# A change to a kernel

A Trainium2 kernel in raw Bass. Each change is traced through the code before it is run; then its result is given, and at the end why.

## The kernel

This version passes the check below. Parts that the changes do not touch are left out, as marked.

~~~python
from contextlib import ExitStack
import concourse.bass as bass
from concourse import mybir
from concourse.alu_op_type import AluOpType as ALU
# ... lines 5 to 10 stand in the diff
BATCH = 4
QUERIES = 128
CTX = 2048
DIM = 512
KT = DIM // P
EPS = 1e-5
HEADS = 16
DHEAD = 64
# ... lines 19 to 31 left out
LHEADS = 16
LD = DIM // LHEADS
# ... lines 34 to 40 stand in the diff
def wait(eng, sem, value):
    if isinstance(value, int) and value <= 0:
        return
    eng.wait_ge(sem, value)
def context_rows(nc, ctx, d, keep):
    def sb(name, shape, dt=F32):
        return ctx.enter_context(nc.sbuf_tensor(name, shape, dt))
    def sem(name):
        return ctx.enter_context(nc.semaphore(name))
# ... lines 50 to 95 left out
        tr = nc.tensor.transpose(r["ps_tr"][:, k, :], r["row_in"][:, slot, k * P:(k + 1) * P], r["ident"][:])
# ... lines 97 to 110 left out
    cols = slice(slot * P, (slot + 1) * P)
# ... lines 112 to 119 left out
        def sb(name, shape, dt=F32):
            return ctx.enter_context(nc.sbuf_tensor(name, shape, dt))
        def sem(name):
            return ctx.enter_context(nc.semaphore(name))
# ... lines 124 to 133 left out
        ones = sb("ones", [P, ROW_TILES, HEADS, 1])
# ... lines 135 to 140 left out
        raw_landed = [sem(f"a_raw_landed{i}") for i in range(2)]
        raw_hi = sem("a_raw_hi")
        raw_lo = sem("a_raw_lo")
        const_ready = sem("a_const_ready")
# ... lines 145 to 163 left out
        block = ctx.enter_context(nc.Block())
# ... lines 165 to 240 left out
            def link(ins):
                chain[0] += 1
                ins.then_inc(dve_step, 1)
                dve.wait_ge(dve_step, chain[0])
# ... lines 245 to 292 left out
        def _(pe):
            pe.wait_ge(const_ready, 4)
            for b in range(BATCH):
                pe.wait_ge(norm_ready, BATCH + b + 1)
                for t in range(KT):
                    tr = nc.tensor.transpose(ps[:, b, t * P:(t + 1) * P], x_in[:, b, t * P:(t + 1) * P], keep["ident"][:])
                tr.then_inc(tr_ready, 1)
            pe.wait_ge(lat_ready, BATCH)
            pe.wait_ge(wq_landed, 16)
            for m in range(PAIRS):
                if m >= 7:
                    pe.wait_ge(q_lo, m - 6)
                for t in range(KT):
                    mm = nc.tensor.matmul(ps[:, q_bank(m), :], wq[:, t, m * P:(m + 1) * P], lat_t[:, t, :],
                                          start=(t == 0), stop=(t == KT - 1))
                mm.then_inc(q_ready, 1)
                if m < ROW_TILES:
                    transpose_row_tile(nc, rows, pe, m, m)
def attend(nc, d, keep, rows):
    with ExitStack() as ctx:
        def sb(name, shape, dt=F32):
            return ctx.enter_context(nc.sbuf_tensor(name, shape, dt))
        def psum(name, shape):
            return ctx.enter_context(nc.psum_tensor(name, shape, F32))
        def sem(name):
            return ctx.enter_context(nc.semaphore(name))
# ... lines 319 to 370 left out
        def run(eng, step):
            for t in range(STEPS):
                step(0, t)
            with eng.Fori(0, BATCH - 1) as b:
                for t in range(STEPS, STEPS + BSTEPS):
                    step(b, t)
            for t in range(STEPS, BSTEPS + VALUE_LAG + 2):
                step(BATCH - 1, t)
# ... lines 379 to 398 left out
        block = ctx.enter_context(nc.Block())
# ... lines 400 to 424 left out
                                     rows["source"][b * ROWS_OF_BATCH + tile]).then_inc(rows["row_landed"][slot], 16)
# ... lines 426 to 625 left out
        def _(pe):
# ... lines 627 to 679 left out
            def weigh(b, pair):
                if exists(b, pair):
# ... lines 682 to 687 left out
                    for j in range(2):
                        wait(pe, p_lo_ready, b * (2 * BSTEPS) + (2 * pair + j + 1))
                        for i in range(ROW_TILES):
# ... lines 691 to 695 left out
                            mm = nc.tensor.matmul(sums[:, j, :], v_hi[:, i, 2 * m + j, :], p_parts[:, 1, j, cols],
# ... lines 697 to 711 left out
def mix(nc, d, keep):
    with ExitStack() as ctx:
        def sb(name, shape, dt=F32):
            return ctx.enter_context(nc.sbuf_tensor(name, shape, dt))
        def sem(name):
            return ctx.enter_context(nc.semaphore(name))
        x3, xt_hi, xt_lo = (keep[n] for n in ("x3", "xt_hi", "xt_lo"))
        ident, wo, routed = keep["ident"], keep["wo"], keep["routed"]
# ... lines 720 to 723 left out
        x_res = sb("x_res", [P, BATCH, DIM])
        qkv_hi = [keep["gate_hi"]] + [sb(f"qkv_hi{j}", [P, KT, DIM], F32R)[:] for j in (1, 2)]
        qkv_lo = [keep["gate_lo"]] + [sb(f"qkv_lo{j}", [P, KT, DIM], F32R)[:] for j in (1, 2)]
# ... lines 727 to 733 stand in the diff
        var_eps = sb("c_var_eps", [P, BATCH])
        rstd = sb("c_rstd", [P, BATCH])
# ... lines 736 to 750 left out
        qkv_landed = [sem(f"c_qkv_landed{j}") for j in range(3)]
        qkv_hi_ready = sem("c_qkv_hi_ready")
        qkv_lo_ready = sem("c_qkv_lo_ready")
        proj_landed = sem("c_proj_landed")
        const_ready = sem("c_const_ready")
        attn_turned = sem("c_attn_turned")
        attn_t_ready = [sem(f"c_attn_t_ready{i}") for i in range(2)]
        wo_done = sem("c_wo_done")
# ... lines 759 to 783 left out
        def tiles(name):
            return d[name].rearrange("(t p) n -> p t n", p=P)
        products = [(0, 0), (0, 1), (0, 2), (1, 0), (1, 1), (1, 2), (2, 0), (2, 1), (3, 0), (3, 1), (2, 2), (3, 2)]
        until_keys = {i: n + 1 for n, (i, j) in enumerate(products) if j == 1}
        block = ctx.enter_context(nc.Block())
        @block.sync
        def _(sp):
            sp.dma_start(late[:], d["attn_scratch"][2]).then_inc(late_landed, 16)
            sp.dma_start(x_res[:], d["x"].rearrange("b n d -> n b d")).then_inc(x_landed, 16)
            sp.dma_start(bo, rows_of("bo", DIM)).then_inc(small_landed, 16)
            sp.dma_start(qkv_b[:], rows_of("qkv_b", 3 * DIM)).then_inc(small_landed, 16)
# ... lines 795 to 805 stand in the diff
            nc.gpsimd.memset(half[:], 0.5).then_inc(const_ready, 1)
            for e in range(EXPERTS):
                number = nc.gpsimd.memset(keep["numbers"][:, e:e + 1], float(e))
            number.then_inc(const_ready, 1)
            pool.wait_ge(const_ready, 3)
# ... lines 811 to 816 stand in the diff
                                        ALU.pow).then_inc(rstd_ready, 1)
            for i, b in enumerate(batch_of):
                powers(i, b)
            for i, b in enumerate(batch_of):
                pool.wait_ge(sums_ready, i + 1)
                nc.gpsimd.tensor_tensor(norms[:, b, :], sums[:, b, :], half[:, b, :], ALU.pow).then_inc(roots_ready, 1)
            for b in range(BATCH):
                powers(BATCH + b, b)
        @block.scalar
        def _(act):
# ... lines 827 to 840 stand in the diff
            for i, b in enumerate(batch_of):
                act.wait_ge(qkv_ready, until_keys[i])
                nc.scalar.activation(squares[b], qkv[:, b, 0:2 * DIM], ACT.Square).then_inc(squares_ready, 1)
# ... lines 844 to 851 left out
            for b in range(BATCH):
                act.wait_ge(x_turned, BATCH + b + 1)
                cols = slice(b * P, (b + 1) * P)
# ... lines 855 to 857 left out
        def _(dve):
            chain = [0]
            def link(ins):
                chain[0] += 1
                ins.then_inc(dve_step, 1)
                dve.wait_ge(dve_step, chain[0])
            def variance(source, b):
                link(nc.vector.bn_stats(stats[:, b, :], source[:, b, :]))
                link(nc.vector.bn_aggr(mean_var[:, b, :], stats[:, b, :]))
                nc.vector.tensor_scalar(var_eps[:, b:b + 1], mean_var[:, b, 1:2], EPS, None, ALU.add).then_inc(var_ready, 1)
            def normalise(source, n, b):
                dve.wait_ge(rstd_ready, n + 1)
# ... lines 870 to 878 stand in the diff
                                      ps[:, 2 * i, :].rearrange("p (t n) -> p t n", n=P)).then_inc(attn_t_ready[0], 1)
            dve.wait_ge(x_landed, 16)
            dve.wait_ge(small_landed, 16 * 4)
            for b in range(BATCH):
                add = nc.vector.tensor_tensor(x_res[:, b, :], x_res[:, b, :], bo, ALU.add)
            link(add)
            def rows_low(i):
                b = batch_of[i]
                cols = slice(b * P, (b + 1) * P)
                dve.wait_ge(hi_ready, i + 1)
                nc.vector.tensor_tensor(xt_lo[:, :, cols], ps[:, 4 + b, :].rearrange("p (t n) -> p t n", n=P),
                                        xt_hi[:, :, cols].bitcast(F32), ALU.subtract).then_inc(lo_ready, 1)
            for i, b in enumerate(batch_of):
                dve.wait_ge(wo_done, i + 1)
                link(nc.vector.tensor_tensor(x_res[:, b, :], ps[:, b, :], x_res[:, b, :], ALU.add))
# ... lines 894 to 900 stand in the diff
                rows_low(i)
            def unit(i):
# ... lines 903 to 908 left out
                nc.vector.tensor_tensor(heads, heads, scale, ALU.mult).then_inc(unit_ready, 1)
            for n, (i, j) in enumerate(products):
                b = batch_of[i]
                dve.wait_ge(qkv_done, n + 1)
                nc.vector.tensor_tensor(qkv[:, b, j * DIM:(j + 1) * DIM], ps[:, n % 8, :],
                                        qkv_b[:, j * DIM:(j + 1) * DIM], ALU.add).then_inc(qkv_ready, 1)
                if j == 1:
                    dve.wait_ge(squares_ready, i + 1)
                    nc.vector.tensor_reduce(sums[:, b, :], squares[b].rearrange("p (h e) -> p h e", e=LD), AX_X,
                                            ALU.add).then_inc(sums_ready, 1)
# ... lines 919 to 927 left out
            for b in range(BATCH):
                add = nc.vector.tensor_tensor(x_res[:, b, :], x_res[:, b, :], proj_b, ALU.add)
# ... lines 930 to 948 left out
        def _(pe):
            def turn(out_bank, source, done):
                for t in range(KT):
                    tr = nc.tensor.transpose(ps[:, out_bank, t * P:(t + 1) * P], source[:, t * P:(t + 1) * P], ident[:])
                tr.then_inc(done, 1)
# ... lines 954 to 985 left out
            for i, b in enumerate(batch_of):
                pe.wait_ge(unit_ready, i + 1)
                turn(4 + b, qkv[:, b, 0:DIM], q_turned)
                for g in range(KT):
                    k = qkv[:, b, DIM + g * P:DIM + (g + 1) * P]
                    v = qkv[:, b, 2 * DIM + g * P:2 * DIM + (g + 1) * P]
                    mm = nc.tensor.matmul(ps[:, b, g * P:(g + 1) * P], k, v, start=True, stop=True)
                mm.then_inc(kv_done, 1)
            for i, b in enumerate(batch_of):
                pe.wait_ge(kv_ready, i + 1)
                pe.wait_ge(q_t_ready, i + 1)
                for g in range(KT):
                    mm = nc.tensor.matmul(ps[:, b, g * P:(g + 1) * P], kv[:, g, b * P:(b + 1) * P],
# ... lines 999 to 1001 left out
            for b in range(BATCH):
                pe.wait_ge(out_t_ready, b + 2 if b < BATCH - 1 else BATCH)
                for t in range(KT):
                    mm = nc.tensor.matmul(ps[:, 4 + b, :], out_t[:, t, b * P:(b + 1) * P], proj_w[:, t, :],
                                          start=(t == 0), stop=(t == KT - 1))
                mm.then_inc(proj_done, 1)
# ... lines 1008 to 1010 left out
            for b in range(BATCH):
                pe.wait_ge(x_t_ready, b + 1)
                for t in range(KT):
                    mm = nc.tensor.matmul(ps[:, 4, b * EXPERTS:(b + 1) * EXPERTS], x_t[:, t, b * P:(b + 1) * P],
                                          router_w[:, t, :], start=(t == 0), stop=(t == KT - 1))
            mm.then_inc(logits_done, 1)
def experts(nc, d, keep):
    with ExitStack() as ctx:
        def sb(name, shape, dt=F32):
# ... lines 1020 to 1097 stand in the diff
            def link(ins):
# ... lines 1099 to 1195 stand in the diff
            return ctx.enter_context(nc.sbuf_tensor(name, shape, dt))
        def sem(name):
            return ctx.enter_context(nc.semaphore(name))
        keep = {"ident": sb("ident", [P, P]), "minus_half": sb("minus_half", [P, 8])}
# ... lines 1200 to 1224 left out
        keep["x3"] = sb("x3", [P, BATCH, DIM])
        keep["xt_hi"] = sb("xt_hi", [P, KT, TOKENS], F32R)
# ... lines 1227 to 1237 stand in the diff
    import numpy as np
    import concourse.bacc as bacc
    from concourse.bass_utils import run_bass_kernel_spmd
# ... lines 1241 to 1246 stand in the diff
        "x": a["x"],
        "ctx": a["ctx_1024"],
# ... lines 1249 to 1257 left out
        "wo": a["L0_xattn_Wo"],
        "bo": a["L0_xattn_bo"],
        "qkv_w": a["L0_attn_qkv_w"],
        "qkv_b": a["L0_attn_qkv_b"],
# ... lines 1262 to 1270 stand in the diff
    for name, value in arrays.items():
        value = np.ascontiguousarray(value)
        feed[f"in_{name}"] = value
        d[name] = nc.dram_tensor(f"in_{name}", value.shape, mybir.dt.from_np(value.dtype), kind="ExternalInput").ap()
# ... lines 1275 to 1278 left out
~~~

## The check

Each version is built for the chip and then run in the instruction-level simulator with its race detector on. The run must end, and the outputs must be finite and agree with the reference within bounds. A version can fail by a data race, a semaphore race, a deadlock, NaN or inf, wrong values, a read of memory that it has not written, or a refusal by the build. The simulator fills memory that was never written with NaN and refuses most reads of bytes that still belong to an earlier tile. The race detector takes semaphore waits and drains, with what follows from them, as order. Queue order serves between TensorE's matmuls and transposes, except in the row-tile case below; on another engine it does not order a compute instruction's write after an earlier compute instruction's read, whatever the distance. It also counts as data races, when nothing orders them, two engines on one PSUM bank and 32-partition quadrant, reads included; two matmuls from different row tiles of one tiling mode into one bank and quadrant; and two Pool instructions in which different Q7 cores both read or both write the same 16 partitions, the cores being counted from each operand's start partition. A wait on an engine's compute instruction covers its earlier compute instructions. Most reads of SBUF or PSUM bytes last written under another tensor's name are refused, padding included.

## Change 1, to the kernel above

~~~diff
--- before.py
+++ after.py
@@ -5,6 +5,7 @@
 F32 = mybir.dt.float32
 F32R = mybir.dt.float32r
 U32 = mybir.dt.uint32
+I32 = mybir.dt.int32
 ACT = mybir.ActivationFunctionType
 AX_X = mybir.AxisListType.X
 P = 128
@@ -34,7 +35,8 @@
 NORM_EPS = 1e-12
 GROUP = P // LD
 EXPERTS = 8
-ALL_EXPERTS = EXPERTS + 1
+EXTRAS = 7
+BLOCKS = EXPERTS + EXTRAS
 GATE, UP, DOWN = range(3)
 WEIGHTS = ("gate", "up", "down")
 TOKENS = BATCH * QUERIES
@@ -727,7 +729,8 @@
         qkv_b = sb("qkv_b", [P, 3 * DIM])
         proj_w = sb("proj_w", [P, KT, DIM])
         router_w = sb("router_w", [P, KT, EXPERTS])
-        x_norm = sb("x_norm", [P, BATCH, DIM])
+        x_norm = keep["x_norm"]
+        zeros = keep["zeros"]
         qkv = sb("qkv", [P, BATCH, 3 * DIM])
         stats = sb("c_stats", [P, BATCH, 6])
         mean_var = sb("c_mean_var", [P, BATCH, 2])
@@ -795,11 +798,17 @@
             sp.dma_start(proj_b, rows_of("proj_b", DIM)).then_inc(small_landed, 16)
             sp.dma_start(router_w[:], tiles("router_w")).then_inc(small_landed, 16)
             for j in range(3):
-                sp.dma_start(keep["raw"][j][:], tiles("qkv_w")[:, :, j * DIM:(j + 1) * DIM]).then_inc(qkv_landed[j], 16)
+                sp.dma_start(keep["split_raw"][j], tiles("qkv_w")[:, :, j * DIM:(j + 1) * DIM]).then_inc(qkv_landed[j], 16)
             sp.dma_start(proj_w[:], tiles("proj_w")).then_inc(proj_landed, 16)
             for w in (GATE, UP, DOWN):
                 sp.wait_ge(qkv_lo_ready, w + 1)
-                sp.dma_start(keep["raw"][w][:], d[WEIGHTS[w]][0].rearrange("(t p) n -> p t n", p=P)).then_inc(keep["raw_landed"][w], 16)
+                sp.dma_start(keep["split_raw"][w], d[WEIGHTS[w]][0]).then_inc(keep["split_landed"][w], 16)
+            sp.wait_ge(wo_done, BATCH)
+            sp.dma_start(keep["split_raw"][3], d["gate"][1]).then_inc(keep["split_landed"][3], 16)
+            sp.dma_start(keep["down_room"], d["down"][1]).then_inc(keep["down_landed"][0], 16)
+            sp.wait_ge(const_ready, 3 + GROUP + 1)
+            sp.dma_start(d["row_scratch"].rearrange("(j p) n -> p j n", p=P),
+                         zeros[:].unsqueeze(1).to_broadcast([P, BLOCKS, DIM])).then_inc(keep["rows_zeroed"], 16)
         @block.gpsimd
         def _(pool):
             nc.gpsimd.memset(block_mask[:], 0.0).then_inc(const_ready, 1)
@@ -811,6 +820,17 @@
             for g in range(GROUP):
                 nc.gpsimd.memset(block_mask[g * LD:(g + 1) * LD, g * LD:(g + 1) * LD], 1.0).then_inc(const_ready, 1)
                 pool.wait_ge(const_ready, 3 + g + 1)
+            nc.gpsimd.memset(zeros[:], 0.0).then_inc(const_ready, 1)
+            for e in range(EXPERTS):
+                nc.gpsimd.memset(keep["starts"][:, e:e + 1], float(e * P))
+                nc.gpsimd.memset(keep["extra_at"][:, e:e + 1], float((EXPERTS - 1 - e) * P))
+            for s in range(EXTRAS):
+                nc.gpsimd.memset(keep["slots"][:, s:s + 1], float(s))
+            nc.gpsimd.memset(keep["all_ones"][:], 1.0)
+            nc.gpsimd.memset(keep["below"][:], 1.0).then_inc(const_ready, 1)
+            pool.wait_ge(const_ready, 3 + GROUP + 2)
+            nc.gpsimd.affine_select(out=keep["below"][:], in_=keep["below"][:], compare_op=ALU.is_gt, fill=0.0,
+                                    base=0, pattern=[[1, P]], channel_multiplier=-1).then_inc(const_ready, 1)
             def powers(n, b):
                 pool.wait_ge(var_ready, n + 1)
                 nc.gpsimd.tensor_tensor(rstd[:, b:b + 1], var_eps[:, b:b + 1], keep["minus_half"][:, 0:1],
@@ -827,14 +847,14 @@
             def turned(out, bank, done):
                 nc.scalar.activation(out, ps[:, bank, :].rearrange("p (t n) -> p t n", n=P), ACT.Copy).then_inc(done, 1)
             def split_high(w):
-                act.wait_ge(keep["raw_landed"][w], 16)
-                nc.scalar.activation(keep["gate_hi"], keep["raw"][w][:], ACT.Copy).then_inc(keep["raw_hi"][w], 1)
+                act.wait_ge(keep["split_landed"][w], 16)
+                nc.scalar.activation(keep["gate_hi"], keep["split_raw"][w], ACT.Copy).then_inc(keep["split_hi"], 1)
             for i, b in enumerate(batch_of):
                 act.wait_ge(attn_turned, 2 * i + 2)
                 turned(attn_t[:, KT:2 * KT, b * P:(b + 1) * P], 2 * i + 1, attn_t_ready[1])
             for j in range(3):
                 act.wait_ge(qkv_landed[j], 16)
-                nc.scalar.activation(qkv_hi[j], keep["raw"][j][:], ACT.Copy).then_inc(qkv_hi_ready, 1)
+                nc.scalar.activation(qkv_hi[j], keep["split_raw"][j], ACT.Copy).then_inc(qkv_hi_ready, 1)
             for i, b in enumerate(batch_of):
                 act.wait_ge(x_turned, i + 1)
                 turned(xt_hi[:, :, b * P:(b + 1) * P], 4 + b, hi_ready)
@@ -870,9 +890,9 @@
                 nc.vector.tensor_scalar(x_norm[:, b, :], source[:, b, :], mean_var[:, b, 0:1],
                                         rstd[:, b:b + 1], ALU.subtract, ALU.mult).then_inc(norm_ready, 1)
             def split_low(w):
-                dve.wait_ge(keep["raw_hi"][w], 1)
-                nc.vector.tensor_tensor(keep["gate_lo"], keep["raw"][w][:], keep["gate_hi"].bitcast(F32),
-                                        ALU.subtract).then_inc(keep["raw_lo"][w], 1)
+                dve.wait_ge(keep["split_hi"], 1)
+                nc.vector.tensor_tensor(keep["gate_lo"], keep["split_raw"][w], keep["gate_hi"].bitcast(F32),
+                                        ALU.subtract).then_inc(keep["split_lo"], 1)
             for i, b in enumerate(batch_of):
                 dve.wait_ge(attn_turned, 2 * i + 1)
                 nc.vector.tensor_copy(attn_t[:, 0:KT, b * P:(b + 1) * P],
@@ -894,7 +914,7 @@
                 variance(x_res, b)
                 if i < 3:
                     dve.wait_ge(qkv_hi_ready, i + 1)
-                    nc.vector.tensor_tensor(qkv_lo[i], keep["raw"][i][:], qkv_hi[i].bitcast(F32),
+                    nc.vector.tensor_tensor(qkv_lo[i], keep["split_raw"][i], qkv_hi[i].bitcast(F32),
                                             ALU.subtract).then_inc(qkv_lo_ready, 1)
                 normalise(x_res, i, b)
             for i in range(BATCH):
@@ -1020,78 +1040,187 @@
             return ctx.enter_context(nc.sbuf_tensor(name, shape, dt))
         def sem(name):
             return ctx.enter_context(nc.semaphore(name))
-        x3, xt_hi, xt_lo, routed = (keep[n] for n in ("x3", "xt_hi", "xt_lo", "routed"))
-        raw = keep["raw"]
-        w_hi = [keep["gate_hi"]] + [sb(f"{n}_hi", [P, KT, DIM], F32R)[:] for n in ("up", "down")]
-        w_lo = [keep["gate_lo"]] + [sb(f"{n}_lo", [P, KT, DIM], F32R)[:] for n in ("up", "down")]
+        x3, xt_hi, xt_lo, routed, x_norm = (keep[n] for n in ("x3", "xt_hi", "xt_lo", "routed", "x_norm"))
+        numbers, slots, starts, extra_at, below, ones = (keep[n] for n in ("numbers", "slots", "starts", "extra_at", "below", "all_ones"))
+        raw, down = keep["split_raw"], [keep["down_room"]] + [sb(f"down{i}", [P, KT, DIM])[:] for i in range(2)]
+        w_hi = [keep["gate_hi"]] + [sb(f"w_hi{i}", [P, KT, DIM], F32R)[:] for i in range(1, 4)]
+        w_lo = [keep["gate_lo"]] + [sb(f"w_lo{i}", [P, KT, DIM], F32R)[:] for i in range(1, 4)]
         silu = sb("silu", [P, 2, TOKENS])
         hidden = sb("hidden", [P, 2, TOKENS])
         h_hi = sb("h_hi", [P, KT, TOKENS], F32R)
         h_lo = sb("h_lo", [P, KT, TOKENS], F32R)
         y = sb("y", [P, BATCH, DIM])
+        rows = keep["attn_early"].rearrange("p a (t n) -> p (a t) n", n=DIM)
+        rt_hi = sb("rt_hi", [P, 2, KT, P], F32R)
+        rt_lo = sb("rt_lo", [P, 2, KT, P], F32R)
+        ht = sb("ht", [P, 2, KT, P])
+        y_out = keep["attn_last"].rearrange("p (a n) -> p a n", n=DIM)
         total = sb("total", [P, BATCH])
         top = sb("top", [P, BATCH, 8])
         top_at = sb("top_at", [P, BATCH, 8], U32)
         top_atf = sb("top_atf", [P, BATCH, 8])
-        share = sb("share", [P, 2, BATCH, EXPERTS])
-        weight = sb("weight", [P, BATCH])
+        chosen = sb("chosen", [P, 2, BATCH, EXPERTS])
+        before = sb("before", [P, BATCH + 1, EXPERTS])
+        both = sb("both", [P, BATCH, EXPERTS])
+        extra = sb("extra", [P, 4, EXPERTS + 4])
+        count = sb("count", [P, 2, EXPERTS])
+        place = sb("place", [P, BATCH, EXPERTS])
+        spread = sb("spread", [P, 2, BATCH, EXPERTS])
+        pos_f = sb("pos_f", [P, 2, BATCH])
+        pos = sb("pos", [P, 2, BATCH], I32)
+        past = sb("past", [P, EXTRAS, EXPERTS])
+        owner_f = sb("owner_f", [P, EXTRAS])
+        owner = sb("owner", [P, EXTRAS], I32)
         ps_gate = ctx.enter_context(nc.psum_tensor("ps_gate", [P, 2, 512], F32))
         ps_up = ctx.enter_context(nc.psum_tensor("ps_up", [P, 2, 512], F32))
         ps_y = ctx.enter_context(nc.psum_tensor("ps_y", [P, BATCH, 512], F32))
-        raw_landed, raw_hi, raw_lo = keep["raw_landed"], keep["raw_hi"], keep["raw_lo"]
+        ps_rows = ps_gate[:, 1, :].rearrange("p (t n) -> p t n", n=P)
+        ps_turn = ps_up[:, 1, :].rearrange("p (t n) -> p t n", n=P)
+        ranks = ps_y[:, 0, 0:BATCH * EXPERTS].rearrange("p (b e) -> p b e", e=EXPERTS)
+        counts = ps_y[:, 0, BATCH * EXPERTS:(BATCH + 1) * EXPERTS]
+        gathered = [h_hi[:].bitcast(F32), h_lo[:].bitcast(F32)]
+        raw_landed, split_hi, split_lo = keep["split_landed"], keep["split_hi"], keep["split_lo"]
+        down_landed = keep["down_landed"]
         gate_up_done = sem("gate_up_done")
         silu_ready = sem("silu_ready")
         hidden_ready = sem("hidden_ready")
         h_hi_ready = sem("h_hi_ready")
         h_lo_ready = sem("h_lo_ready")
-        down_done = sem("down_done")
+        shared_done = sem("shared_done")
         exp_ready = sem("exp_ready")
         router_step = sem("router_step")
-        weight_ready = sem("weight_ready")
+        before_ready = sem("before_ready")
+        ranks_done = sem("ranks_done")
+        pos_ready = sem("pos_ready")
+        owner_ready = sem("owner_ready")
+        scattered = sem("scattered")
+        rows_landed = [sem(f"rows_landed{i}") for i in range(3)]
+        rows_turned = sem("rows_turned")
+        rt_hi_ready = sem("rt_hi_ready")
+        rt_lo_ready = sem("rt_lo_ready")
+        gate_done = sem("gate_done")
+        up_done = sem("up_done")
+        e_silu_ready = sem("e_silu_ready")
+        e_hidden_ready = sem("e_hidden_ready")
+        h_turned = sem("h_turned")
+        ht_ready = sem("ht_ready")
+        e_down_done = sem("e_down_done")
+        y_copied = sem("y_copied")
+        e_stored = [sem(f"e_stored{i}") for i in range(2)]
+        fetched = [sem(f"fetched{b}") for b in range(BATCH)]
         y_added = sem("y_added")
+        out_ready = sem("out_ready")
+        first_added = sem("first_added")
         y_stored = sem("y_stored")
-        def run(eng, expert):
-            expert(0, first=True, last=False)
-            with eng.Fori(1, ALL_EXPERTS - 1) as e:
-                expert(e, first=False, last=False)
-            expert(ALL_EXPERTS - 1, first=False, last=True)
+        def unit_of(j, w):
+            return 3 + 2 * j + w
         block = ctx.enter_context(nc.Block())
         @block.sync
         def _(sp):
-            def expert(e, first, last):
-                if not first:
-                    for w in (GATE, UP, DOWN):
-                        wait(sp, raw_lo[w], e)
-                        sp.dma_start(raw[w][:], d[WEIGHTS[w]][e].rearrange("(t p) n -> p t n", p=P)).then_inc(raw_landed[w], 16)
-            run(sp, expert)
-            for b in range(BATCH):
-                sp.wait_ge(y_added, BATCH * (ALL_EXPERTS - 1) + b + 1)
+            def load_unit(v, expert):
+                sp.wait_ge(split_lo, v - 3)
+                sp.dma_start(raw[v % 4], d[WEIGHTS[(v - 3) % 2]][expert]).then_inc(raw_landed[v % 4], 16)
+            def load_down(j, expert):
+                if j >= 3:
+                    sp.wait_ge(e_down_done, j - 2)
+                sp.dma_start(down[j % 3], d["down"][expert]).then_inc(down_landed[j % 3], 16)
+            def load_rows(j):
+                if j >= 3:
+                    sp.wait_ge(rows_turned, j - 2)
+                sp.dma_start(rows[:, j % 3, :], d["row_scratch"][j * P:(j + 1) * P, :]).then_inc(rows_landed[j % 3], 16)
+            expert_of = {j: j + 1 for j in range(EXPERTS)}
+            def find_expert(j):
+                if j >= EXPERTS:
+                    s = j - EXPERTS
+                    expert_of[j] = sp.value_load(owner[0:1, s:s + 1], min_val=1, max_val=EXPERTS)
+            load_unit(unit_of(0, UP), 1)
+            load_unit(unit_of(1, GATE), 2)
+            load_down(1, 2)
+            load_unit(unit_of(1, UP), 2)
+            load_unit(unit_of(2, GATE), 3)
+            sp.wait_ge(scattered, 16 * 2 * BATCH)
+            load_rows(0)
+            load_rows(1)
+            sp.wait_ge(owner_ready, 1)
+            for j in range(2, BLOCKS):
+                if j > 2:
+                    find_expert(j)
+                    load_unit(unit_of(j, GATE), expert_of[j])
+                load_unit(unit_of(j, UP), expert_of[j])
+                load_rows(j)
+                load_down(j, expert_of[j])
+            for b in range(BATCH):
+                sp.wait_ge(out_ready, b + 1)
                 sp.dma_start(d["out"][b], y[:, b, :]).then_inc(y_stored, 16)
             sp.wait_ge(y_stored, 16 * BATCH)
+        @block.gpsimd
+        def _(pool):
+            pool.wait_ge(keep["rows_zeroed"], 16)
+            pool.wait_ge(pos_ready, 1)
+            for b in range(BATCH):
+                for k in range(2):
+                    nc.gpsimd.indirect_dma_start(d["row_scratch"], bass.IndirectOffsetOnAxis(pos[:, k, b:b + 1], 0),
+                                                 x_norm[:, b, :], None).then_inc(scattered, 16)
+            for i in range(2):
+                pool.wait_ge(e_stored[i], 16 * ((BLOCKS + 1 - i) // 2))
+            for b in range(BATCH):
+                for k in range(2):
+                    nc.gpsimd.indirect_dma_start(gathered[k][:, b, :], None, d["y_scratch"],
+                                                 bass.IndirectOffsetOnAxis(pos[:, k, b:b + 1], 0)).then_inc(fetched[b], 16)
         @block.scalar
         def _(act):
-            def split_high(w, e):
-                wait(act, raw_landed[w], 16 * (e + 1))
-                if w == DOWN:
-                    wait(act, down_done, BATCH * e)
-                else:
-                    wait(act, gate_up_done, KT * e)
-                nc.scalar.activation(w_hi[w], raw[w][:], ACT.Copy).then_inc(raw_hi[w], 1)
-            split_high(UP, 0)
+            def split_high(v):
+                act.wait_ge(raw_landed[v % 4], 16 * (v // 4 + 1))
+                if v == 4:
+                    act.wait_ge(gate_up_done, KT)
+                elif v == 5:
+                    act.wait_ge(gate_up_done, KT)
+                elif v == 6:
+                    act.wait_ge(shared_done, BATCH)
+                elif v >= 7:
+                    act.wait_ge(up_done if (v - 7) % 2 else gate_done, (v - 7) // 2 + 1)
+                nc.scalar.activation(w_hi[v % 4], raw[v % 4], ACT.Copy).then_inc(split_hi, 1)
+            def rows_high(j):
+                act.wait_ge(rows_turned, j + 1)
+                if j >= 2:
+                    act.wait_ge(up_done, j - 1)
+                nc.scalar.activation(rt_hi[:, j % 2], ps_rows, ACT.Copy).then_inc(rt_hi_ready, 1)
             nc.scalar.activation(routed[:], routed[:], ACT.Exp).then_inc(exp_ready, 1)
-            def expert(e, first, last):
-                split_high(DOWN, e)
-                for f in range(KT):
-                    n = e * KT + f
-                    wait(act, gate_up_done, n + 1)
-                    wait(act, hidden_ready, n - 1)
-                    nc.scalar.activation(silu[:, f % 2, :], ps_gate[:, f % 2, :], ACT.Silu).then_inc(silu_ready, 1)
-                    wait(act, hidden_ready, n + 1)
-                    nc.scalar.activation(h_hi[:, f, :], hidden[:, f % 2, :], ACT.Copy).then_inc(h_hi_ready, 1)
-                if not last:
-                    split_high(GATE, e + 1)
-                    split_high(UP, e + 1)
-            run(act, expert)
+            split_high(1)
+            split_high(2)
+            split_high(3)
+            for f in range(KT):
+                act.wait_ge(gate_up_done, f + 1)
+                if f >= 2:
+                    act.wait_ge(hidden_ready, f - 1)
+                nc.scalar.activation(silu[:, f % 2, :], ps_gate[:, f % 2, :], ACT.Silu).then_inc(silu_ready, 1)
+                act.wait_ge(hidden_ready, f + 1)
+                nc.scalar.activation(h_hi[:, f, :], hidden[:, f % 2, :], ACT.Copy).then_inc(h_hi_ready, 1)
+            split_high(4)
+            rows_high(0)
+            for j in range(BLOCKS + 1):
+                if j + 1 < BLOCKS:
+                    split_high(unit_of(j + 1, GATE))
+                if j >= 1:
+                    act.wait_ge(h_turned, j)
+                    if j >= 3:
+                        act.wait_ge(e_down_done, j - 2)
+                    nc.scalar.activation(ht[:, (j - 1) % 2], ps_turn, ACT.Copy).then_inc(ht_ready, 1)
+                if j < BLOCKS:
+                    act.wait_ge(gate_done, j + 1)
+                    if j >= 2:
+                        act.wait_ge(e_hidden_ready, j - 1)
+                    nc.scalar.activation(silu[:, j % 2, :], ps_gate[:, 0, :], ACT.Silu).then_inc(e_silu_ready, 1)
+                if j + 1 < BLOCKS:
+                    rows_high(j + 1)
+                    split_high(unit_of(j + 1, UP))
+                if j >= 1:
+                    act.wait_ge(e_down_done, j)
+                    if j >= 3:
+                        act.wait_ge(e_stored[(j - 1) % 2], 16 * ((j - 1) // 2))
+                    nc.scalar.activation(y_out[:, (j - 1) % 2, :], ps_y[:, (j - 1) % 2, :], ACT.Copy).then_inc(y_copied, 1)
+                    act.wait_ge(y_copied, j)
+                    nc.scalar.dma_start(d["y_scratch"][(j - 1) * P:j * P, :], y_out[:, (j - 1) % 2, :]).then_inc(e_stored[(j - 1) % 2], 16)
         @block.vector
         def _(dve):
             chain = [0]
@@ -1099,97 +1228,202 @@
                 chain[0] += 1
                 ins.then_inc(router_step, 1)
                 dve.wait_ge(router_step, chain[0])
-            def split_low(w, e):
-                wait(dve, raw_hi[w], e + 1)
-                nc.vector.tensor_tensor(w_lo[w], raw[w][:], w_hi[w].bitcast(F32), ALU.subtract).then_inc(raw_lo[w], 1)
-            def router_probabilities():
+            def per_token(a):
+                return a.unsqueeze(2).to_broadcast([P, BATCH, EXPERTS])
+            def split_low(v):
+                dve.wait_ge(split_hi, v + 1)
+                nc.vector.tensor_tensor(w_lo[v % 4], raw[v % 4], w_hi[v % 4].bitcast(F32), ALU.subtract).then_inc(split_lo, 1)
+            def rows_low(j):
+                dve.wait_ge(rt_hi_ready, j + 1)
+                nc.vector.tensor_tensor(rt_lo[:, j % 2], ps_rows, rt_hi[:, j % 2].bitcast(F32), ALU.subtract).then_inc(rt_lo_ready, 1)
+            def choose():
                 dve.wait_ge(exp_ready, 1)
                 link(nc.vector.tensor_reduce(total[:], routed[:], AX_X, ALU.add))
                 link(nc.vector.reciprocal(total[:], total[:]))
-                for b in range(BATCH):
-                    prob = nc.vector.tensor_scalar(routed[:, b, :], routed[:, b, :], total[:, b:b + 1], None, ALU.mult)
-                link(prob)
-            def router_best():
+                link(nc.vector.tensor_tensor(routed[:], routed[:], per_token(total[:]), ALU.mult))
                 for b in range(BATCH):
                     best = nc.vector.max(top[:, b, :], routed[:, b, :])
                 link(best)
                 for b in range(BATCH):
                     where = nc.vector.max_index(top_at[:, b, :], top[:, b, :], routed[:, b, :])
                 link(where)
-                nc.vector.tensor_copy(top_atf[:], top_at[:])
+                link(nc.vector.tensor_copy(top_atf[:], top_at[:]))
+                every = numbers[:].unsqueeze(1).to_broadcast([P, BATCH, EXPERTS])
+                for k in range(2):
+                    one = nc.vector.tensor_tensor(chosen[:, k], every, per_token(top_atf[:, :, k]), ALU.is_equal)
+                link(one)
+                nc.vector.memset(before[:, 0, :], 0.0)
+                link(nc.vector.tensor_tensor(both[:], chosen[:, 0], chosen[:, 1], ALU.add))
+                nc.vector.tensor_copy(before[:, 1, :], both[:, 0, :])
+                link(nc.vector.memset(extra[:], 0.0))
+                for b in range(1, BATCH):
+                    so_far = nc.vector.tensor_tensor(before[:, b + 1, :], before[:, b, :], both[:, b, :], ALU.add)
+                    if b < BATCH - 1:
+                        link(so_far)
+                so_far.then_inc(before_ready, 1)
+            def shares():
                 link(nc.vector.tensor_tensor(total[:], top[:, :, 0], top[:, :, 1], ALU.add))
                 link(nc.vector.tensor_scalar(total[:], total[:], 1e-9, None, ALU.add))
                 link(nc.vector.reciprocal(total[:], total[:]))
-            def router_shares():
-                for b in range(BATCH):
-                    scaled = nc.vector.tensor_scalar(top[:, b, 0:2], top[:, b, 0:2], total[:, b:b + 1], None, ALU.mult)
-                link(scaled)
+                link(nc.vector.tensor_tensor(top[:, :, 0:2], top[:, :, 0:2],
+                                             total[:].unsqueeze(2).to_broadcast([P, BATCH, 2]), ALU.mult))
+            def find_places():
+                dve.wait_ge(ranks_done, 1)
+                def seen(i):
+                    return extra[:, i, 4:4 + EXPERTS]
+                link(nc.vector.tensor_scalar(count[:, 0, :], counts, P + 0.5, None, ALU.is_gt))
+                link(nc.vector.scalar_tensor_tensor(count[:, 1, :], counts, 2 * P + 0.5, count[:, 0, :], ALU.is_gt, ALU.add))
+                link(nc.vector.scalar_tensor_tensor(seen(0), counts, 3 * P + 0.5, count[:, 1, :], ALU.is_gt, ALU.add))
+                for i, by in enumerate((1, 2, 4)):
+                    link(nc.vector.tensor_tensor(seen(i + 1), seen(i), extra[:, i, 4 - by:4 - by + EXPERTS], ALU.add))
+                link(nc.vector.tensor_tensor(count[:, 0, :], seen(3), seen(0), ALU.subtract))
+                link(nc.vector.scalar_tensor_tensor(count[:, 1, :], count[:, 0, :], float(P), extra_at[:], ALU.mult, ALU.add))
+                link(nc.vector.scalar_tensor_tensor(place[:], ranks, P - 0.5, count[:, 1, :].unsqueeze(1).to_broadcast([P, BATCH, EXPERTS]),
+                                                    ALU.is_gt, ALU.mult))
+                link(nc.vector.tensor_tensor(place[:], ranks, place[:], ALU.add))
+                link(nc.vector.tensor_tensor(place[:], place[:], starts[:].unsqueeze(1).to_broadcast([P, BATCH, EXPERTS]), ALU.add))
                 for k in range(2):
-                    for b in range(BATCH):
-                        part = nc.vector.tensor_scalar(share[:, k, b, :], keep["numbers"][:], top_atf[:, b, k:k + 1],
-                                                       top[:, b, k:k + 1], ALU.is_equal, ALU.mult)
+                    part = nc.vector.tensor_tensor(spread[:, k], chosen[:, k], place[:], ALU.mult)
                 link(part)
-                link(nc.vector.tensor_tensor(share[:, 0], share[:, 0], share[:, 1], ALU.add))
-            split_low(UP, 0)
-            router = (router_probabilities, router_best, router_shares)
-            def expert(e, first, last):
-                split_low(DOWN, e)
-                for f in range(KT):
-                    n = e * KT + f
-                    wait(dve, silu_ready, n + 1)
-                    wait(dve, h_lo_ready, n - 1)
-                    nc.vector.tensor_tensor(hidden[:, f % 2, :], ps_up[:, f % 2, :], silu[:, f % 2, :], ALU.mult).then_inc(hidden_ready, 1)
-                    wait(dve, h_hi_ready, n + 1)
-                    nc.vector.tensor_tensor(h_lo[:, f, :], hidden[:, f % 2, :], h_hi[:, f, :].bitcast(F32), ALU.subtract).then_inc(h_lo_ready, 1)
-                    if first and f < len(router):
-                        router[f]()
-                if not last:
-                    split_low(GATE, e + 1)
-                    split_low(UP, e + 1)
-                if not first:
-                    wait(dve, y_added, BATCH * e)
-                    nc.vector.tensor_copy(weight[:], share[:, 0, :, e - 1]).then_inc(weight_ready, 1)
-                    wait(dve, weight_ready, e)
-                for b in range(BATCH):
-                    wait(dve, down_done, BATCH * e + (b + 1))
-                    if first:
-                        add = nc.vector.tensor_tensor(y[:, b, :], ps_y[:, b, :], x3[:, b, :], ALU.add)
-                    else:
-                        add = nc.vector.scalar_tensor_tensor(y[:, b, :], ps_y[:, b, :], weight[:, b:b + 1], y[:, b, :],
-                                                             ALU.mult, ALU.add)
-                    add.then_inc(y_added, 1)
-            run(dve, expert)
+                link(nc.vector.tensor_reduce(pos_f[:], spread[:], AX_X, ALU.add))
+                nc.vector.tensor_copy(pos[:], pos_f[:]).then_inc(pos_ready, 1)
+            def find_owners():
+                link(nc.vector.tensor_tensor(past[:], extra[:, 3, 4:4 + EXPERTS].unsqueeze(1).to_broadcast([P, EXTRAS, EXPERTS]),
+                                             slots[:].unsqueeze(2).to_broadcast([P, EXTRAS, EXPERTS]), ALU.is_le))
+                link(nc.vector.tensor_reduce(owner_f[:], past[:], AX_X, ALU.add))
+                link(nc.vector.tensor_scalar(owner_f[:], owner_f[:], EXPERTS - 1.0, 1.0, ALU.min, ALU.add))
+                nc.vector.tensor_copy(owner[:], owner_f[:]).then_inc(owner_ready, 1)
+            split_low(1)
+            choose()
+            split_low(2)
+            for f in range(KT):
+                dve.wait_ge(silu_ready, f + 1)
+                if f >= 2:
+                    dve.wait_ge(h_lo_ready, f - 1)
+                nc.vector.tensor_tensor(hidden[:, f % 2, :], ps_up[:, f % 2, :], silu[:, f % 2, :], ALU.mult).then_inc(hidden_ready, 1)
+                dve.wait_ge(h_hi_ready, f + 1)
+                nc.vector.tensor_tensor(h_lo[:, f, :], hidden[:, f % 2, :], h_hi[:, f, :].bitcast(F32), ALU.subtract).then_inc(h_lo_ready, 1)
+                if f == 0:
+                    find_places()
+                    find_owners()
+                if f == 1:
+                    shares()
+                    split_low(3)
+            split_low(4)
+            for b in range(BATCH):
+                dve.wait_ge(shared_done, b + 1)
+                nc.vector.tensor_tensor(y[:, b, :], ps_y[:, b, :], x3[:, b, :], ALU.add).then_inc(y_added, 1)
+            rows_low(0)
+            for j in range(BLOCKS):
+                if j + 1 < BLOCKS:
+                    split_low(unit_of(j + 1, GATE))
+                dve.wait_ge(e_silu_ready, j + 1)
+                dve.wait_ge(up_done, j + 1)
+                if j >= 2:
+                    dve.wait_ge(h_turned, j - 1)
+                nc.vector.tensor_tensor(hidden[:, j % 2, :], ps_up[:, 0, :], silu[:, j % 2, :], ALU.mult).then_inc(e_hidden_ready, 1)
+                if j + 1 < BLOCKS:
+                    rows_low(j + 1)
+                    split_low(unit_of(j + 1, UP))
+            for b in range(BATCH):
+                dve.wait_ge(fetched[b], 32)
+                dve.wait_ge(y_added, b + 1)
+                nc.vector.scalar_tensor_tensor(y[:, b, :], gathered[0][:, b, :], top[:, b, 0:1], y[:, b, :],
+                                               ALU.mult, ALU.add).then_inc(first_added, 1)
+                dve.wait_ge(first_added, b + 1)
+                nc.vector.scalar_tensor_tensor(y[:, b, :], gathered[1][:, b, :], top[:, b, 1:2], y[:, b, :],
+                                               ALU.mult, ALU.add).then_inc(out_ready, 1)
         @block.tensor
         def _(pe):
             def product(out, left, right, first, last):
                 nc.tensor.matmul(out, left[0], right[0], start=first, stop=False)
                 nc.tensor.matmul(out, left[0], right[1], start=False, stop=False)
                 return nc.tensor.matmul(out, left[1], right[0], start=False, stop=last)
-            def expert(e, first, last):
-                for f in range(KT):
-                    wait(pe, hidden_ready, e * KT + (f - 1))
-                    for out, w in ((ps_gate, GATE), (ps_up, UP)):
-                        if f == 0:
-                            wait(pe, raw_lo[w], e + 1)
-                        for t in range(KT):
-                            cols = slice(f * P, (f + 1) * P)
-                            mm = product(out[:, f % 2, :], (w_hi[w][:, t, cols], w_lo[w][:, t, cols]),
-                                         (xt_hi[:, t, :], xt_lo[:, t, :]), t == 0, t == KT - 1)
-                    mm.then_inc(gate_up_done, 1)
-                wait(pe, raw_lo[DOWN], e + 1)
+            def turn(to, source, t):
+                return nc.tensor.transpose(to[:, t, :], source[:, t * P:(t + 1) * P], keep["ident"][:])
+            def rank_tokens():
+                pe.wait_ge(before_ready, 1)
+                nc.tensor.matmul(ps_y[:, 0, 0:(BATCH + 1) * EXPERTS], ones[:], before[:].rearrange("p b e -> p (b e)"),
+                                 start=True, stop=False)
+                nc.tensor.matmul(ps_y[:, 0, 0:BATCH * EXPERTS], below[:], both[:].rearrange("p b e -> p (b e)"),
+                                 start=False, stop=True).then_inc(ranks_done, 1)
+            for f in range(KT):
+                if f >= 2:
+                    pe.wait_ge(hidden_ready, f - 1)
+                for out, w in ((ps_gate, GATE), (ps_up, UP)):
+                    if f == 0:
+                        pe.wait_ge(split_lo, w + 1)
+                    for t in range(KT):
+                        cols = slice(f * P, (f + 1) * P)
+                        mm = product(out[:, f % 2, :], (w_hi[w][:, t, cols], w_lo[w][:, t, cols]),
+                                     (xt_hi[:, t, :], xt_lo[:, t, :]), t == 0, t == KT - 1)
+                mm.then_inc(gate_up_done, 1)
+                if f == 0:
+                    rank_tokens()
+            pe.wait_ge(split_lo, DOWN + 1)
+            pe.wait_ge(pos_ready, 1)
+            for t in range(KT):
+                pe.wait_ge(h_lo_ready, t + 1)
+                for b in range(BATCH):
+                    cols = slice(b * P, (b + 1) * P)
+                    mm = product(ps_y[:, b, :], (h_hi[:, t, cols], h_lo[:, t, cols]),
+                                 (w_hi[DOWN][:, t, :], w_lo[DOWN][:, t, :]), t == 0, t == KT - 1)
+                    if t == KT - 1:
+                        mm.then_inc(shared_done, 1)
+            pe.wait_ge(rows_landed[0], 16)
+            for t in range(KT):
+                tr = turn(ps_rows, rows[:, 0, :], t)
+            tr.then_inc(rows_turned, 1)
+            for j in range(BLOCKS + 1):
+                if j < BLOCKS:
+                    pe.wait_ge(rt_lo_ready, j + 1)
+                    if j >= 1:
+                        pe.wait_ge(e_silu_ready, j)
+                    v = unit_of(j, GATE)
+                    pe.wait_ge(split_lo, v + 1)
+                if j >= 1:
+                    pe.wait_ge(e_hidden_ready, j)
+                    if j >= 2:
+                        pe.wait_ge(ht_ready, j - 1)
                 for t in range(KT):
-                    wait(pe, h_lo_ready, e * KT + (t + 1))
-                    if t == 0:
-                        wait(pe, y_added, BATCH * e)
-                    for b in range(BATCH):
-                        cols = slice(b * P, (b + 1) * P)
-                        mm = product(ps_y[:, b, :], (h_hi[:, t, cols], h_lo[:, t, cols]),
-                                     (w_hi[DOWN][:, t, :], w_lo[DOWN][:, t, :]), t == 0, t == KT - 1)
-                        if t == KT - 1:
-                            mm.then_inc(down_done, 1)
-            run(pe, expert)
+                    if j < BLOCKS:
+                        mm = product(ps_gate[:, 0, :], (rt_hi[:, j % 2, t, :], rt_lo[:, j % 2, t, :]),
+                                     (w_hi[v % 4][:, t, :], w_lo[v % 4][:, t, :]), t == 0, t == KT - 1)
+                    if j >= 1:
+                        tr = turn(ps_turn, hidden[:, (j - 1) % 2, :], t)
+                if j < BLOCKS:
+                    mm.then_inc(gate_done, 1)
+                if j >= 1:
+                    tr.then_inc(h_turned, 1)
+                if j < BLOCKS:
+                    v = unit_of(j, UP)
+                    pe.wait_ge(split_lo, v + 1)
+                    if j + 1 < BLOCKS:
+                        pe.wait_ge(rows_landed[(j + 1) % 3], 16 * ((j + 1) // 3 + 1))
+                    for t in range(KT):
+                        mm = product(ps_up[:, 0, :], (rt_hi[:, j % 2, t, :], rt_lo[:, j % 2, t, :]),
+                                     (w_hi[v % 4][:, t, :], w_lo[v % 4][:, t, :]), t == 0, t == KT - 1)
+                        if j + 1 < BLOCKS:
+                            tr = turn(ps_rows, rows[:, (j + 1) % 3, :], t)
+                    mm.then_inc(up_done, 1)
+                    if j + 1 < BLOCKS:
+                        tr.then_inc(rows_turned, 1)
+                if j >= 1:
+                    m = j - 1
+                    pe.wait_ge(ht_ready, m + 1)
+                    pe.wait_ge(down_landed[m % 3], 16 * (m // 3 + 1))
+                    if m >= 2:
+                        pe.wait_ge(y_copied, m - 1)
+                    else:
+                        pe.wait_ge(y_added, BATCH)
+                    for t in range(KT):
+                        mm = nc.tensor.matmul(ps_y[:, m % 2, :], ht[:, m % 2, t, :], down[m % 3][:, t, :],
+                                              start=(t == 0), stop=(t == KT - 1))
+                    mm.then_inc(e_down_done, 1)
 def program(nc, d):
     d["q_scratch"] = nc.dram_tensor("q_scratch", (PAIRS, P, BATCH, 2 * QUERIES), F32).ap()
+    d["row_scratch"] = nc.dram_tensor("row_scratch", (BLOCKS * P, DIM), F32).ap()
+    d["y_scratch"] = nc.dram_tensor("y_scratch", (BLOCKS * P, DIM), F32).ap()
     d["attn_scratch"] = nc.dram_tensor("attn_scratch", (BATCH, P, INNER), F32).ap()
     with ExitStack() as ctx:
         def sb(name, shape, dt=F32):
@@ -1227,11 +1461,19 @@
         keep["xt_lo"] = sb("xt_lo", [P, KT, TOKENS], F32R)
         keep["routed"] = sb("routed", [P, BATCH, EXPERTS])
         keep["numbers"] = sb("numbers", [P, EXPERTS])
-        keep["raw"] = [sb(f"{n}_raw", [P, KT, DIM]) for n in WEIGHTS]
+        for n in ("starts", "extra_at"):
+            keep[n] = sb(n, [P, EXPERTS])
+        keep["slots"] = sb("slots", [P, EXTRAS])
+        keep["below"], keep["all_ones"] = (sb(n, [P, P]) for n in ("below", "all_ones"))
+        keep["zeros"] = sb("zeros", [P, DIM])
+        keep["x_norm"] = sb("x_norm", [P, BATCH, DIM])
+        keep["split_raw"] = [sb(f"{n}_raw", [P, KT, DIM])[:] for n in WEIGHTS] + [keep["wo"][:, 0:KT, :]]
+        keep["down_room"] = keep["wo"][:, KT:2 * KT, :]
         keep["gate_hi"], keep["gate_lo"] = keep["x_hi"][:, 0], keep["x_hi"][:, 1]
-        keep["raw_landed"] = [sem(f"{n}_landed") for n in WEIGHTS]
-        keep["raw_hi"] = [sem(f"{n}_hi_ready") for n in WEIGHTS]
-        keep["raw_lo"] = [sem(f"{n}_lo_ready") for n in WEIGHTS]
+        keep["split_landed"] = [sem(f"split_landed{i}") for i in range(4)]
+        keep["split_hi"], keep["split_lo"] = sem("split_hi"), sem("split_lo")
+        keep["down_landed"] = [sem(f"down_landed{i}") for i in range(3)]
+        keep["rows_zeroed"] = sem("rows_zeroed")
         mix(nc, d, keep)
         experts(nc, d, keep)
 def kernel(**inputs):
@@ -1241,6 +1483,8 @@
     a = {name: np.asarray(value) for name, value in inputs.items()}
     def column(v):
         return v.reshape(KT, P).T
+    def tiled(w):
+        return np.ascontiguousarray(w.reshape(-1, KT, P, DIM).transpose(0, 2, 1, 3))
     wkv = a["L0_xattn_Wkv"]
     wk = wkv[:, :INNER].reshape(DIM, HEADS // 4, 4, 2, HALF).transpose(0, 1, 3, 4, 2).reshape(DIM, INNER)
     arrays = {
@@ -1262,9 +1506,9 @@
         "proj_w": a["L0_attn_proj_w"],
         "proj_b": a["L0_attn_proj_b"],
         "router_w": a["L0_ffn_router_w"],
-        "gate": np.concatenate([a["L0_ffn_sg"][None], a["L0_ffn_wg"]]),
-        "up": np.concatenate([a["L0_ffn_su"][None], a["L0_ffn_wu"]]),
-        "down": np.concatenate([a["L0_ffn_sd"][None], a["L0_ffn_wd"]]),
+        "gate": tiled(np.concatenate([a["L0_ffn_sg"][None], a["L0_ffn_wg"]])),
+        "up": tiled(np.concatenate([a["L0_ffn_su"][None], a["L0_ffn_wu"]])),
+        "down": tiled(np.concatenate([a["L0_ffn_sd"][None], a["L0_ffn_wd"]])),
     }
     nc = bacc.Bacc("TRN2", target_bir_lowering=False, num_devices=1, dynamic_dma_scratch_size=2048)
     feed, d = {}, {}
~~~

### Trace

1. Hunks in order.
- Header: `I32`; `EXTRAS = 7`, `BLOCKS = 15` replace `ALL_EXPERTS`.
- `mix`: `x_norm` and `zeros` come from `keep`; raw weights become `split_raw[0..3]`, slot 3 and `down_room` being halves of `keep["wo"]`; SP preloads gate[1] and down[1] and zeroes `row_scratch`.
- `mix`, Pool: constants `zeros`, `starts`, `extra_at`, `slots`, `all_ones`, `below`.
- `mix`, ACT/DVE: the split counters become `split_hi`, `split_lo`.
- `experts`: a dense pass over 9 experts becomes a shared expert plus 15 routed blocks, with rank, scatter, gather and new PSUM views.
- `program`, `kernel`: scratch DRAM, kept buffers, weights tiled on the host.

2. Pool constants. `const_ready` counts block_mask 1, half 2, numbers 3, then `GROUP` = 128/32 = 4 to 7, `zeros` 8, `below` 9, affine_select 10. SP waits 3+4+1 = 8 before reading `zeros`; Pool waits 9 before the in-place select. All increments are Pool's, in queue order, and the new memsets cover 128 partitions from 0, so each core keeps its own lanes. The select keeps 1 where i - p > 0, giving `below[p,i]` = 1 for p < i, an exclusive rank when used as lhsT.

3. Overwriting `wo`. Are the wo matmuls finished? `sp.wait_ge(wo_done, BATCH)` precedes both DMAs, and that semaphore counts one finished product per batch. Shapes: INNER = 16*64 = 1024, so 8 row tiles of `wo` split into two halves of KT = 4. The declared dtype is left out.

4. Unit slots. v = 0,1,2 are the shared weights; block j uses 3+2j and 4+2j; slot v%4. `load_unit` waits `split_lo` v-3: v=4 waits 1 (unit 0 split), v=9 waits 6 (unit 5), v=32 waits 29 (unit 28). Each is the previous user of that raw slot. `raw_landed` is 16*(v//4+1): v=3 is 16, v=4 is 32. For `w_hi`, v=4,5 wait `gate_up_done` 4; v=6 waits `shared_done` 4; v=7 waits gate_done 1 (unit 3); v=8 up_done 1 (unit 4); v=9 gate_done 2 (unit 5). `w_lo` follows through `split_hi`, which ACT raises after those waits.

5. Ranking. `before` holds 5*8 = 40 columns, `both` 32. The ones matmul opens the group on ps_y bank 0 and the second adds into its first 32 columns, leaving ranks plus counts. DVE reads that bank after `ranks_done`; PE next writes it after `pos_ready`, raised after the last such read. The 8 count columns are in the first matmul only; the skill says `last_mm` has no observable effect on hardware, so their values are complete there.

6. Placement arithmetic. Thresholds 128.5, 256.5, 384.5 give 0 to 3 extra blocks. Shifts 1, 2, 4 read `extra[:, i, 4-by:...]`, down to column 0, zeroed by the memset. Inclusive minus own is the exclusive prefix. For expert e, rank 128, prefix q: 128 + e*128 + (7-e)*128 + q*128 = 1024 + q*128. Can extras exceed 7? Sum of floor((c-1)/128) with total 1024 is at most 7 with eight used experts, and 6 with two at 512. Rows stay inside 15*128. `owner` counts cumulative values at most s, clamped to 7, plus 1: range 1..8, matching `value_load`. Every dependent DVE pair passes through `link`; `before` ends in `before_ready`.

7. Shared expert. f=0,1 use banks 0,1; f=2 waits hidden_ready 1, after silu 0 read ps_gate and hidden 0 read ps_up. PE waits `rank_tokens` after f=0; DVE runs `choose` before silu_ready, needing only Exp and `split_hi` 2. No cycle. DVE then waits ranks_done, already queued behind f=0 on PE.

8. Handover of banks. `ps_rows` is ps_gate bank 1 and `ps_turn` ps_up bank 1. PE writes them after `h_lo_ready` 4, which follows the f=3 silu and hidden reads. DVE's first block write to `hidden[:,0]` is a write after its own h_lo read; queue order would not serve, but `up_done` 1 follows PE's wait on h_lo_ready 4.

9. Routed loop. j=0: PE waits rt_lo_ready 1, split_lo 4, multiplies gate into ps_gate bank 0; then split_lo 5, rows_landed[1] 16, up into ps_up bank 0 with transposes into `ps_rows`, whose two readers ended at rt_lo_ready 1. j=7: gate waits e_silu_ready 7; turn waits e_hidden_ready 7 and ht_ready 6; the up product is behind e_hidden_ready 7, the last reader of ps_up bank 0; down of m=6 waits ht_ready 7, down_landed[0] 48 and y_copied 5 for bank 0. j=15: only turn 14 and down 14, waiting ht_ready 15 and down_landed[2] 80.

10. SBUF reuse there. `ht` slot (j-1)%2 waits e_down_done j-2; `silu` waits e_hidden_ready j-1; `hidden` waits h_turned j-1; `rt_hi` waits up_done j-1 for block j-2, whose `rt_lo` reader precedes that product. `y_out` at j=3 waits e_stored[0] 16. Each matches the slot's previous user.

11. Can SP starve PE? Block j+1's rows come after down j, which waits e_down_done j-2, done in PE trip j-2. Up j+1 waits split of up j-1, emitted in DVE trip j-2. Rows j wait rows_turned j-2. All lie behind trip j's need, so no circle. The first rows wait for 128 on `scattered`, reached after `pos_ready`; units 4 to 7 are issued before it and need split_lo at most 4, met at f=1.

12. Scatter and gather. Zeroing is ordered by `rows_zeroed`; eight scatters go out with no waits between. Do they collide? Each token-expert pair has a unique rank, so rows are distinct; the skill forbids repeated indices within a DMA. Whether the detector sees actual rows is not shown. Gathers wait e_stored 16*8 and 16*7, totalling 15 stores. They land in `h_hi` and `h_lo`, same names through bitcast, long after `shared_done`; `fetched[b]` 32 covers both.

13. Final add. y waits y_added b+1, then first_added b+1 orders the in-place second add; `top` was scaled and linked at f=1. Host tiling puts (P, KT, DIM) in each expert, matching the raw tiles.

14. Space. `experts` gains two hi/lo weight tiles (16 KiB), two down tiles (16), rt and ht (12), and `keep` gains `x_norm` (8), zeros, masks: about 56 KiB in that phase. Lines 1200 to 1224 of `keep` are left out, so no total can be formed; the visible pieces reach roughly 214 KiB against 224 less a 2 KiB scratch, which is the open risk.

15. Forecast. No printed line yields a race, cycle or wrong index. The riskiest new access is the reuse of ps_y bank 0 for ranks, closed by `pe.wait_ge(pos_ready, 1)`; next are the scatters, kept apart by unique positions. Space and detector treatment of scatters are the residual doubts. The version most likely passes.

Verdict before the run: it passes the check (chance of passing: 72 in 100).

### Result

The version passed the check. It also gave the right result on a Trainium2 chip.

## Why change 1 passed

A near version failed with a data race:

~~~text
RaceCondition: Single-core race (core 0)
WRITE(h_hi) without proper synchronization with prior op READ(zeros) that updates rows_zeroed to 16, but this WRITE only waited on rows_zeroed >= 0. The prior op is SDMA packets on HWDGE queue of SP (qSPDynamicHW) engines 0,1,2,3,4,5,6,7,8,9,10,11,12,13,14,15 (#675 on engine 0).
Prior Instruction I-9960 :  SP DMACopy wait:S[c_const_ready]>=8 out=[dt.float32@row_scratch_set:[[512, 128], [65536, 15], [1, 512]]] in=[dt.float32@zeros_set:[[512, 128], [0, 15], [1, 512]]] queue=qSPDynamicHW mode=Copy oob_is_err=True cce_op=AluOpType.bypass single_packet=False ant_dge_precooked=True  update:S[rows_zeroed]+=16
[cut]
~~~

From that version to this one:

~~~diff
--- before.py
+++ after.py
@@ -731,5 +731,5 @@
         router_w = sb("router_w", [P, KT, EXPERTS])
         x_norm = keep["x_norm"]
-        zeros = sb("zeros", [P, DIM])
+        zeros = keep["zeros"]
         qkv = sb("qkv", [P, BATCH, 3 * DIM])
         stats = sb("c_stats", [P, BATCH, 6])
@@ -1051,9 +1051,9 @@
         h_lo = sb("h_lo", [P, KT, TOKENS], F32R)
         y = sb("y", [P, BATCH, DIM])
-        rows = sb("e_rows", [P, 3, DIM])
+        rows = keep["attn_early"].rearrange("p a (t n) -> p (a t) n", n=DIM)
         rt_hi = sb("rt_hi", [P, 2, KT, P], F32R)
         rt_lo = sb("rt_lo", [P, 2, KT, P], F32R)
         ht = sb("ht", [P, 2, KT, P])
-        y_out = sb("y_out", [P, 2, DIM])
+        y_out = keep["attn_last"].rearrange("p (a n) -> p a n", n=DIM)
         total = sb("total", [P, BATCH])
         top = sb("top", [P, BATCH, 8])
@@ -1466,4 +1466,5 @@
         keep["slots"] = sb("slots", [P, EXTRAS])
         keep["below"], keep["all_ones"] = (sb(n, [P, P]) for n in ("below", "all_ones"))
+        keep["zeros"] = sb("zeros", [P, DIM])
         keep["x_norm"] = sb("x_norm", [P, BATCH, DIM])
         keep["split_raw"] = [sb(f"{n}_raw", [P, KT, DIM])[:] for n in WEIGHTS] + [keep["wo"][:, 0:KT, :]]
~~~

The easiest place to break is the zero fill of `row_scratch`. SP starts it in `mix` with `zeros` as source, and nothing printed in `mix` waits for it to end. The one printed wait on `rows_zeroed` is Pool's, `pool.wait_ge(keep["rows_zeroed"], 16)`, in `experts`. That orders the scatters; ACT's path to its `h_hi` writes contains no such wait.

In the near version `zeros = sb("zeros", [P, DIM])` belonged to `mix`'s ExitStack, so its bytes were free once `mix` closed. The message shows `h_hi` placed over them: WRITE(h_hi) against DMA I-9960's READ(zeros), having waited only `rows_zeroed >= 0`. The writer is not printed; likely it is ACT's copy into `h_hi[:, f, :]`.

Here `keep["zeros"] = sb("zeros", [P, DIM])` is allocated in `program`'s scope and outlives both phases, and `mix` only borrows it by `zeros = keep["zeros"]`. No later tensor takes those bytes, so the late DMA read needs no extra wait.

The deciding rule comes from the message: reuse of a DMA source must be ordered after that DMA. The Trainium skill's DMA page agrees in that it makes the completion semaphore the ordering an author has.

PSUM reuse also holds: `pe.wait_ge(pos_ready, 1)` protects the rank columns in ps_y bank 0.

The trace in hindsight. Steps 5, 8, 9 and 10 hold: the waits guarding PSUM and SBUF reuse recount correctly, and so do `down_landed[0]` 48 and `down_landed[2]` 80 in step 9 and `const_ready` 8 in step 2. 

The trace left a gap. Step 2 checks that `zeros` is written before SP reads it, but no step asks who may overwrite it while the DMA still reads, which is where the near version failed. Step 10 checks `y_out` slots without asking about earlier users of `attn_last`.

Step 3's meaning of `wo_done` and step 14's "roughly 214 KiB" rest on left-out lines. The pass settles the doubts on space and on how the detector treats the scatters, for this build and input.

To carry over. When a phase starts a DMA that a later phase waits for, check how long the source buffer lives: if its scope closes first, every engine whose compute instructions write the reused bytes must be ordered after that DMA's completion, not just the consumer of the result.
